# A change to a kernel

A Trainium2 kernel in raw Bass. Each change is traced through the code before it is run; then its result is given, and at the end why.

## The inputs

From the reference program:

~~~python
kernel_name = 'mk_hybrid_d1_jaxref_r8_65fd55'
~~~

The reference program's inputs, by name, type and shape:

~~~text
L0_attn_a_x: float32 [4, 1024, 128]
L0_attn_a_conv_w: float32 [128, 1, 4]
L0_attn_a_conv_b: float32 [128]
L0_attn_a_qk_w: float32 [256, 128]
L0_attn_a_v_w: float32 [256, 128]
L0_attn_a_g_w: float32 [256, 128]
L0_attn_a_g_b: float32 [256]
L0_attn_a_o_w: float32 [128, 256]
L0_attn_a_ln_g: float32 [128]
L0_attn_a_ln_b: float32 [128]
L0_attn_a_freqs: float32 [16, 16]
L0_attn_a_gamma: float32 [16, 1, 1]
L0_attn_b_Wq: float32 [128, 128]
L0_attn_b_Wk: float32 [128, 128]
L0_attn_b_Wv: float32 [128, 128]
L0_attn_b_Wo: float32 [128, 128]
L0_ffn_wqkv: float32 [2, 128, 1536]
L0_ffn_q_scale: float32 [2, 64]
L0_ffn_k_scale: float32 [2, 64]
L0_ffn_wo: float32 [2, 512, 128]
L0_ffn_ln_g: float32 [2, 128]
L0_ffn_ln_b: float32 [2, 128]
L0_ffn_w1: float32 [2, 128, 682]
L0_ffn_b1: float32 [2, 682]
L0_ffn_w2: float32 [2, 341, 128]
L0_ffn_b2: float32 [2, 128]
~~~

## The kernel

This version passes the check below. Parts that the changes do not touch are left out, as marked.

~~~python
import math
from contextlib import ExitStack
import concourse.bass as bass
from concourse import mybir
P = 128
NB, T = 4, 1024
NT = T // P
PAD = 4
EPS = 1e-5
F32 = mybir.dt.float32
BF16 = mybir.dt.bfloat16
ALU = mybir.AluOpType
ACT = mybir.ActivationFunctionType
AX_X = mybir.AxisListType.X
DEPTH = 2
NH, DH = 8, 64
INNER = NH * DH
NPAIR = NH // 2
WIN = 64
WK = P + WIN
HID_DIM = P * 4 * 2 // 3
NHC = 3
# ... lines 23 to 28 left out
CT = 2
TABLES = 1 + 10 * CT + 1
BH, BD = 16, 8
BG = 4
NG = NB * BH // BG
PARTS = 3
KS9 = PARTS * PARTS * BD
VCOLS = 32
RING = 3
# ... lines 38 to 40 left out
class Count:
    def __init__(self, sem, per, credit=0):
        self.sem, self.per, self.credit = sem, per, credit
    def at(self, g, k):
        return g * self.per + (self.credit + k)
def allocators(nc, ctx, prefix):
    def sb(name, shape, dt=F32):
        return ctx.enter_context(nc.sbuf_tensor(prefix + name, shape, dt))
    def ps(name, shape, dt=F32):
        return ctx.enter_context(nc.psum_tensor(prefix + name, shape, dt))
    def sem(name):
        return nc.alloc_semaphore(prefix + name)
# ... lines 53 to 55 left out
        self.keep, self.chunks, self.banks = keep, chunks, banks
        self.dst, self.rs, self.sq = dst, rs, sq
        self.s_centred = sem("n_centred")
        self.s_squared = sem("n_squared")
        self.s_copied = sem("n_copied")
        self.s_var = sem("n_var")
        self.s_ln = sem("n_ln")
        self.s_rstd = sem("n_rstd")
        self.s_out = sem("n_out")
    def tensor(self, pe, source, ready=None):
        for c in range(self.chunks + 1):
            if c < self.chunks:
                if ready:
                    ready(pe, c)
                if c >= 2:
                    pe.wait_ge(self.s_copied, c - 1)
                pe.matmul(self.banks[c % 2][:, :], self.keep["centre"][:, :], source(c),
                          start=True, stop=True).then_inc(self.s_centred, 1)
            if c >= 1:
                v = c - 1
                pe.wait_ge(self.s_squared, v + 1)
                if v >= 2:
                    pe.wait_ge(self.s_ln, v - 1)
                pe.matmul(self.banks[2 + v % 2][:, :], self.keep["mean"][:, :], self.sq[:, v % 2, :],
                          start=True, stop=True).then_inc(self.s_var, 1)
    def scalar(self, act):
        for c in range(self.chunks + 1):
            if c < self.chunks:
                act.wait_ge(self.s_copied, c + 1)
                if c >= 2:
                    act.wait_ge(self.s_var, c - 1)
                act.activation(self.sq[:, c % 2, :], self.dst(c), ACT.Square).then_inc(self.s_squared, 1)
            if c >= 1:
                v = c - 1
                act.wait_ge(self.s_var, v + 1)
                act.activation(self.rs(v), self.banks[2 + v % 2][:, :], ACT.Ln,
                               bias=self.keep["eps"][:, :]).then_inc(self.s_ln, 1)
        for c in range(self.chunks):
            act.wait_ge(self.s_ln, self.chunks)
            act.activation(self.rs(c), self.rs(c), ACT.Exp, scale=-0.5).then_inc(self.s_rstd, 1)
    def vector(self, dve):
        for c in range(self.chunks):
            dve.wait_ge(self.s_centred, c + 1)
            dve.tensor_copy(self.dst(c), self.banks[c % 2][:, :]).then_inc(self.s_copied, 1)
        for c in range(self.chunks):
            dve.wait_ge(self.s_squared, self.chunks)
            dve.wait_ge(self.s_rstd, c + 1)
            dve.tensor_tensor(self.dst(c), self.dst(c), self.rs(c), ALU.mult).then_inc(self.s_out, 1)
def half_columns(buffer, pad=0):
    return lambda c: buffer[:, c // 2, pad + c % 2 * 512:pad + (c % 2 + 1) * 512]
def ffn_stage(nc, d, keep, stage):
    X, ident, identb = keep["X"], keep["ident"], keep["identb"]
    with nc.cleanup_on_exit(), ExitStack() as ctx:
        sb, ps, sem = allocators(nc, ctx, f"ffn{stage}_")
# ... lines 110 to 117 left out
        QS = sb("QS", [P, DEPTH, 2, DH])
        rope = sb("rope", [P, DEPTH, 2, NT, 2, DH])
# ... lines 120 to 125 left out
        T1 = sb("T1", [P, 2, NH, DH])
        T2 = sb("T2", [P, 2, NH, DH])
# ... lines 128 to 132 left out
        NM = sb("NM", [P, 2, 2, NPAIR])
# ... lines 134 to 136 left out
        PT = sb("PT", [P, 2, NPAIR, P])
# ... lines 138 to 143 left out
        s_set, s_qkv, s_qkv1, s_mlp_w, s_wo, s_w2, s_bias, s_folded, s_w1, s_rope, s_rope1, s_scaled, s_zero = (
            sem(n) for n in ("set", "qkv", "qkv1", "mlp_w", "wo", "w2", "bias", "folded", "w1", "rope", "rope1",
                             "rope_scaled", "zero"))
        n_centred, n_squared, n_var, n_ln, n_rstd, n_out = (
            sem(n) for n in ("n_centred", "n_squared", "n_var", "n_ln", "n_rstd", "n_out"))
# ... lines 149 to 152 left out
        turned, qt, kt, v_mm, v_read = (sem(n) for n in ("turned", "qt", "kt", "v_mm", "v_read"))
        scores, negmax, probs, rden, normed = (
# ... lines 155 to 158 left out
        gelu, hid, u, u_edge, sq2, lnvar, rstd, hn, ynext, x_added = (
# ... lines 160 to 168 left out
        def mlp_at(i, phase):
# ... lines 170 to 173 left out
            at, lag = ahead[phase]
            if phase == "w2" and g - lag == LAST - 1:
                at = 2
# ... lines 177 to 252 left out
        def _(pe):
# ... lines 254 to 269 left out
            def fold_bias():
                pe.wait_ge(s_mlp_w, 16 * 3)
                pe.wait_ge(n_ln, EARLY)
                for l in range(DEPTH):
                    for h in range(2):
                        for j in range(NHC):
                            at = (l * 2 + h) * NHC + j
# ... lines 277 to 313 left out
            def score(x):
# ... lines 315 to 321 left out
                for w in range(2):
                    for e in range(2):
                        rows = slice(e * DH, (e + 1) * DH)
# ... lines 325 to 327 left out
                for p in range(NPAIR):
                    for w in range(2):
                        b, low, high = keys(x, w)
                        for e in range(2):
                            rows = slice(e * DH, (e + 1) * DH)
# ... lines 333 to 465 left out
        def _(act):
# ... lines 467 to 484 left out
            def exps(x, e):
# ... lines 486 to 490 left out
                for p in range(NPAIR):
                    last = act.activation(PB[:, x % 2, e, p, :], s_ps[:, e, p * P:(p + 1) * P], ACT.Exp,
                                          bias=NM[:, x % 2, e, p:p + 1],
# ... lines 494 to 501 left out
            for i in STEPS:
                g = mlp_at(i, "gate2")
                if g is not None:
# ... lines 505 to 508 left out
                    for n, j in enumerate((1, 0, 2)):
                        act.wait_ge(gate_mm, 3 * g + n + 1)
                        act.activation(G[:, j, :], mlp_bank(g, 1, j), ACT.Gelu,
                                       bias=B1[:, g // NT, 1, j:j + 1]).then_inc(gelu, 1)
# ... lines 513 to 740 left out
def attn_a_stage(nc, d, keep):
    X, ident = keep["X"], keep["ident"]
    with nc.cleanup_on_exit(), ExitStack() as ctx:
        sb, ps, sem = allocators(nc, ctx, "attn_a_")
        XIN = sb("XIN", [P, NB, T])
        XN = sb("XN", [P, NB, PAD + T])
        Wq, Wv, Wg = sb("Wq", [P, CT, P]), sb("Wv", [P, CT, P]), sb("Wg", [P, CT, P])
# ... lines 748 to 771 left out
        s_gamma, s_pos, s_ident, s_shared, s_w = (sem(n) for n in ("gamma", "pos", "ident", "shared", "w"))
        s_x = [sem(f"x{b}") for b in range(NB)]
        s_set, s_gp, s_tab, s_turns, s_trig, s_sin = (sem(n) for n in ("set", "gp", "tab", "turns", "trig", "sin"))
# ... lines 775 to 777 left out
        xt, xe, n_centred, n_squared, n_var, n_ln, n_rstd, n_out = (
# ... lines 779 to 783 left out
        kcos, v_mm, av, avg, summed, out_ready = (sem(n) for n in ("kcos", "v_mm", "av", "avg", "summed", "out_ready"))
        o_mm, e_squared, e_var, e_ln, e_rstd, e_gained, e_added = (
            sem(n) for n in ("o_mm", "e_squared", "e_var", "e_ln", "e_rstd", "e_gained", "e_added"))
        NCH = NB * T // 512
# ... lines 788 to 942 left out
        def _(act):
# ... lines 944 to 972 left out
            def square(n):
                for h in range(2):
                    act.wait_ge(qk_mm, 2 * n + h + 1)
                    if n >= 2:
                        act.wait_ge(ss_mm, 2 * (n - 2) + h + 1)
                    act.activation(SQ[:, n % 2, h, :], qk_ps[:, h, :], ACT.Square).then_inc(squared, 1)
# ... lines 979 to 1058 left out
        def _(dve):
# ... lines 1060 to 1071 left out
            at = 1
# ... lines 1073 to 1100 left out
            def decays(c):
# ... lines 1102 to 1107 left out
                dve.scalar_tensor_tensor(out=decay[:, c, :], in0=rdecay[:, c, :], scalar=-1.0, in1=decay[:, c, :],
                                         op0=ALU.mult, op1=ALU.mult).then_inc(s_dr, 1)
                dve.wait_ge(s_dr, c + 1)
                dve.scalar_tensor_tensor(out=rdecay[:, c, 1:T], in0=rdecay[:, c, 1:T], scalar=-1.0,
                                         in1=decay1[:, c, 0:T - 1], op0=ALU.mult, op1=ALU.mult).then_inc(s_ratio, 1)
            def norm_out(k):
                dve.wait_ge(n_rstd, k + 1)
                dve.tensor_tensor(XN[:, k // 2, PAD + k % 2 * 512:PAD + (k % 2 + 1) * 512], qk_ps[:, k % 2, :],
                                  nrs[:, k % 2, :], ALU.mult).then_inc(n_out, 1)
            def convolve(b):
                tap = lambda j: XN[:, b, PAD - 3 + j:PAD - 3 + j + T]
                dve.wait_ge(s_tap, b + 1)
                for j in range(3):
                    if j:
                        dve.wait_ge(conv, 3 * b + j)
                    dve.scalar_tensor_tensor(out=XC[:, b, :], in0=tap(j), scalar=cw[:, j:j + 1], in1=XC[:, b, :],
                                             op0=ALU.mult, op1=ALU.add).then_inc(conv, 1)
            def e_output(j):
# ... lines 1126 to 1128 left out
                dve.scalar_tensor_tensor(out=gained[:, :], in0=e_bank(j, 0), scalar=lg[:, 0:1], in1=ers[:, j % 2, :],
                                         op0=ALU.mult, op1=ALU.mult).then_inc(e_gained, 1)
                dve.wait_ge(e_gained, j + 1)
                x = X[:, half(j)]
                dve.scalar_tensor_tensor(out=x, in0=gained[:, :], scalar=lb[:, 0:1], in1=x,
                                         op0=ALU.add, op1=ALU.add).then_inc(e_added, 1)
            angles(0)
            for b in range(NB):
                norm_out(2 * b)
                norm_out(2 * b + 1)
                if b == 0:
                    angles(1)
                    dve.wait_ge(s_w, 16 * N_W)
# ... lines 1142 to 1144 left out
            for w in WINDOWS:
                if w < NU:
# ... lines 1147 to 1156 left out
                    dve.tensor_tensor(A[:, :], cos[:, c, :], Q[:, PAD - 1:PAD - 1 + T], ALU.add).then_inc(kcos, 1)
                if w < NU:
                    dve.wait_ge(kcos, n + 1)
                    dve.wait_ge(v_mm, n + 1)
                    a = A[:, :].rearrange("p (h t) -> p h t", h=2)
                    dve.tensor_tensor(a, v_ps[:, :, :], a, ALU.mult).then_inc(av, 1)
# ... lines 1163 to 1166 left out
                    dve.tensor_tensor(A[:, :], A[:, :], G[:, n % 4, :], ALU.mult).then_inc(avg, 1)
                for j in e_norm_at(w):
                    e_output(j)
                if w < NU:
                    dve.wait_ge(avg, n + 1)
                    dve.wait_ge(s_ratio, c + 1)
                    dve.tensor_tensor_scan(M[:, :], rdecay[:, c, :], A[:, :], 0.0, ALU.mult, ALU.add).then_inc(summed, 1)
# ... lines 1174 to 1176 left out
                    dve.tensor_tensor(OUT[:, b % 2, c, :], M[:, :], Q[:, PAD:PAD + T], ALU.mult).then_inc(out_ready, 1)
# ... lines 1178 to 1180 left out
def wait(eng, sem, value):
    if not isinstance(value, int) or value > 0:
        eng.wait_ge(sem, value)
def attn_b_stage(nc, d, keep):
    X = keep["X"]
# ... lines 1186 to 1198 stand in the diff
        QS = sb("QS", [KS9 + PARTS, RING, BG, T], BF16)
        KS = sb("KS", [KS9 + PARTS, RING, BG, T], BF16)
        NX = sb("NX", [P, 2, 2, BG, NT])
        NM = sb("NM", [P, 2, BG * NT])
        NP = sb("NP", [P, 2, PARTS, BG * NT], BF16)
        NR = sb("NR", [P, 2, BG * NT])
        zeros = sb("zeros", [P, BG * NT])
        MT = sb("MT", [PARTS * BG * NT, 2, P], BF16)
        PT = sb("PT", [P, 2, BG, T])
        OS = sb("OS", [P, 2, T])
        OA, DA = rope[:, 0:2, :], rope[:, 2:4, :]
        s1_ps = [ps(f"s1_{i}", [P, 512]) for i in range(2)]
# ... lines 1211 to 1225 stand in the diff
        s1_mm, s1_read, maxima, parts = sem("s1_mm"), sem("s1_read"), sem("maxima"), sem("parts")
# ... lines 1227 to 1233 stand in the diff
        def max_group(n, slot):
            m = n + 1 if slot < MAX_SPLIT else n + 2
            return m if 0 <= m < NG else None
        def max_units(slot):
            i = MAX_TILES[slot]
            return [(i, c, g, pack) for c in range(i // 4 + 1) for g, pack in max_heads(i, c)]
# ... lines 1240 to 1264 left out
        def last_max(m):
            i, c, g, pack = max_units(MAX_SPLIT - 1)[-1]
# ... lines 1267 to 1314 stand in the diff
                    sp.dma_start(OA[to, b % 2, cols], OS[32 * g:32 * g + BD, n % 2, cols])\
                      .then_inc(s_back[half][n % 2], 16)
                    sp.dma_start(DA[to, b % 2, cols], OS[32 * g + BD:32 * g + 2 * BD, n % 2, cols])\
                      .then_inc(s_back[half][n % 2], 16)
            def rows(m):
# ... lines 1320 to 1359 stand in the diff
                width = hi - lo
                bank = s1_ps[k % 2]
                wait(pe, s1_read, k - 1)
                diagonal = hi == (i + 1) * P
                if diagonal:
                    at = bank[:, 0:pack * width].rearrange("p (q w) -> p q w", q=pack)[:, :, width - P:width]
# ... lines 1366 to 1372 left out
            def turn_unit(m):
# ... lines 1374 to 1376 left out
                pe.matmul(s1_ps[k % 2][0:PARTS * BG * NT, 0:P], NP[:, m % 2, :, :].rearrange("p a i -> p (a i)"),
                          keep["identb"][:, :], start=True, stop=True).then_inc(s1_mm, 1)
            def exp_unit(n, j, g, pack):
                k = s2_at[n, j, g]
                width = T - j * P
# ... lines 1382 to 1387 stand in the diff
                for q in range(0, pack, each):
                    at = bank[:, q * pitch:q * pitch + each * min(pitch, 512)]\
                        .rearrange("p (q w) -> p q w", q=each)[:, :, 0:P]
                    pe.matmul(at, keep["identb"][:, :], causal[:, 1:2, :].broadcast_to([P, each, P]), start=True,
                              stop=True)
                for q in range(pack):
                    for lo in range(0, width, 512):
                        hi = min(width, lo + 512)
                        last = pe.matmul(bank[:, q * pitch + lo:q * pitch + hi],
                                         KS[:, n % RING, g + q, j * P:(j + 1) * P],
                                         QS[:, n % RING, g + q, j * P + lo:j * P + hi], start=lo > 0, stop=True,
# ... lines 1399 to 1404 stand in the diff
                pe.wait_ge(probs, last_exp(n, j) + 1)
                lo, hi = max(j * P, half * 512), (half + 1) * 512
                for g in range(BG):
                    last = pe.matmul(o_ps[half][VCOLS * g:VCOLS * (g + 1), lo - half * 512:512], VQ[:, n % 2, g, j, :],
                                     PT[:, j % 2, g, lo - j * P:hi - j * P], start=(j == 0),
                                     stop=(j == 4 * half + 3), skip_group_check=True)
                last.then_inc(pv, 1)
            def output_unit(b, half):
                k = s1_at["out", b, half]
                wait(pe, s1_read, k - 1)
# ... lines 1415 to 1421 stand in the diff
                    if m is not None and slot == MAX_SPLIT:
                        pe.wait_ge(s_load[m % RING], 16 * LOADS * (m // RING + 1))
                    heads = exp_heads(slot) if 0 <= n < NG else []
                    v, j = (n, slot - 1) if slot else (n - 1, NT - 1)
                    halves = list(range(j // 4, 2)) if 0 <= v < NG else []
                    pieces, done = len(heads) + len(halves), 0
                    def some_maxima(done):
                        for unit in scores[len(scores) * done // pieces:len(scores) * (done + 1) // pieces]:
                            max_unit(m, *unit)
                        return done + 1
                    for k, (g, pack) in enumerate(heads):
                        exp_unit(n, slot, g, pack)
                        done = some_maxima(done)
                        if slot == TURN_SLOT and k == 0 and n + 1 < NG:
                            turn_unit(n + 1)
                        if len(halves) == 2 and k == len(heads) // 2 - 1:
                            value_block(v, j, halves[0])
                            done = some_maxima(done)
                        if halves and k == len(heads) - 1:
                            value_block(v, j, halves[-1])
                            done = some_maxima(done)
                    if not heads:
                        for unit in scores[:1]:
                            max_unit(m, *unit)
                        if slot == TURN_SLOT and n == -1:
# ... lines 1447 to 1471 stand in the diff
                    act.wait_ge(s_back[half][n % 2], 32 * BG * (n // 2))
                act.activation(OS[:, n % 2, half * 512:(half + 1) * 512], o_ps[half][:, :], ACT.Copy)\
                   .then_inc(o_read[half], 1)
            def exp_unit(n, j, g, pack):
# ... lines 1476 to 1482 left out
                act.activation(PT[:, j % 2, g:g + pack, 0:width],
                               s2_ps[k % 2][:, 0:pack * pitch].rearrange("p (q w) -> p q w", q=pack)[:, :, 0:width],
                               ACT.Exp).then_inc(probs, 1)
            for n in range(NG):
                for j in range(NT):
                    for g, pack in exp_heads(j):
# ... lines 1489 to 1533 stand in the diff
                dve.wait_ge(s1_mm, k + 1)
                dve.tensor_reduce(NX[:, m % 2, c, g:g + pack, i],
                                  s1_ps[k % 2][:, 0:pack * (hi - lo)].rearrange("p (q w) -> p q w", q=pack),
# ... lines 1537 to 1544 left out
            def turn_unit(m):
# ... lines 1546 to 1549 left out
                dve.tensor_copy(MT[:, m % 2, :], s1_ps[k % 2][0:PARTS * BG * NT, 0:P]).then_inc(s1_read, 1)
            def denominators(b, lo, hi):
                half = lo // 512
                for i in range(2):
                    dve.wait_ge(s_back[half][i], 32 * BG * (2 * b + 2))
                dve.reciprocal(DA[:, b % 2, lo:hi], DA[:, b % 2, lo:hi]).then_inc(s_rden, 1)
            def scale(b, half):
# ... lines 1557 to 1560 left out
            def output_unit(b, half):
# ... lines 1562 to 1564 left out
                dve.tensor_tensor(x, s1_ps[k % 2][:, :], x, ALU.add).then_inc(s1_read, 1)
# ... lines 1566 to 1596 left out
        @block.gpsimd
        def _(pool):
            pool.memset(zeros[:, :], 0.0).then_inc(s_set, 1)
# ... lines 1600 to 1613 stand in the diff
                    .then_inc(vq, 1)
            def offsets(m):
                i = m % 2
# ... lines 1617 to 1621 left out
                pool.tensor_tensor(part(0), nm, zeros[:, :], ALU.add).then_inc(parts, 1)
                pool.wait_ge(parts, 4 * m + 1)
                pool.tensor_tensor(nr, nm, part(0), ALU.subtract).then_inc(parts, 1)
                pool.wait_ge(parts, 4 * m + 2)
                pool.tensor_tensor(part(1), nr, zeros[:, :], ALU.add).then_inc(parts, 1)
# ... lines 1627 to 1636 stand in the diff
        sb, ps, sem = allocators(nc, ctx, "out_")
        O = sb("O", [P, NB * NT, P])
        bank = [ps(f"bank{i}", [P, 512]) for i in range(4)]
        s_turned, s_copied, s_stored = sem("turned"), sem("copied"), sem("stored")
# ... lines 1641 to 1643 left out
        def _(pe):
            for n in range(N):
                if n >= 4:
                    pe.wait_ge(s_copied, n - 3)
                for i in range(4):
                    at = (4 * n + i) * P
# ... lines 1650 to 1665 left out
def network(nc, d, out):
    part = lambda name: {k[len(name) + 1:]: v for k, v in d.items() if k.startswith(name + "_")}
    shared = part("shared")
    with ExitStack() as ctx:
        sb = lambda name, shape, dt=F32: ctx.enter_context(nc.sbuf_tensor(name, shape, dt))
        keep = {"X": sb("X", [P, NB * T]), "ident": sb("ident", [P, P]), "identb": sb("identb", [P, P], BF16),
                "mean": sb("mean", [P, P]), "centre": sb("centre", [P, P]), "eps": sb("eps", [P, 1])}
# ... lines 1673 to 1690 left out
def xpos_tables(np):
    half = np.arange(0, DH, 2, dtype=np.float32)
# ... lines 1693 to 1696 left out
    scale = base[None, :] ** ((t - T // 2) / (WIN // 2)).astype(np.float64)[:, None]
# ... lines 1698 to 1702 left out
def rope_tables(np):
    dim = np.arange(0, BD, 2, dtype=np.float32)
    inv_freq = np.float32(1.0) / np.float32(10000.0) ** (dim / np.float32(BD))
    angle = (np.arange(T, dtype=np.float32)[None, :] * inv_freq[:, None]).astype(np.float64)
    angle = np.tile(np.repeat(angle, 2, 0), (BH, 1))
    sign = np.where(np.arange(P) % 2, 1.0, -1.0)[:, None]
    cos, sin = np.cos(angle), np.sin(angle) * sign
    s = 1.0 / np.sqrt(np.float64(BD))
    return np.stack([cos * s, sin * s, cos, sin], 1).astype(np.float32)
def kernel(**inputs):
# ... lines 1713 to 1715 left out
    from concourse.bass_utils import run_bass_kernel_spmd
    a = {name[len("L0_"):]: np.ascontiguousarray(value) for name, value in inputs.items()}
    tiles = lambda v: v.reshape(CT, P).T
    column = lambda v: v.reshape(P, 1)
    pairs = np.arange(P) ^ 1
    bf16 = ml_dtypes.bfloat16
    arrays = {
        "shared_ident": np.eye(P, dtype=np.float32),
        "shared_identb": np.eye(P, dtype=np.float32).astype(bf16),
        "shared_mean": np.full((P, P), 1.0 / P, np.float32),
        "shared_centre": (np.eye(P) - 1.0 / P).astype(np.float32),
# ... lines 1727 to 1740 left out
        "attn_a_ln_g": column(a["attn_a_ln_g"]),
        "attn_a_ln_b": column(a["attn_a_ln_b"]),
        "ffn_band": band_masks(np).astype(bf16),
        "ffn_rope": xpos_tables(np),
        "attn_b_causal": causal_masks(np).astype(bf16),
        "attn_b_rope": rope_tables(np),
        "attn_b_ones": np.ones((PARTS, T), np.float32).astype(bf16),
        "attn_b_WqT": a["attn_b_Wq"].T,
        "attn_b_WqpT": a["attn_b_Wq"][pairs].T,
        "attn_b_WkT": a["attn_b_Wk"].T,
        "attn_b_WkpT": a["attn_b_Wk"][pairs].T,
        "attn_b_WvT": a["attn_b_Wv"].T,
        "attn_b_WoT": a["attn_b_Wo"].T,
    }
    chunked = lambda v: np.concatenate([v, np.zeros(v.shape[:-1] + (NHC * HC - HID_DIM,), v.dtype)], -1)\
        .reshape(v.shape[:-1] + (NHC, HC))
# ... lines 1757 to 1774 left out
~~~

## The check

Each version is built for the chip and then run in the instruction-level simulator with its race detector on. The run must end, and the outputs must be finite and agree with the reference within bounds. A version can fail by a data race, a semaphore race, a deadlock, NaN or inf, wrong values, a read of memory that it has not written, or a refusal by the build. The simulator fills memory that was never written with NaN and refuses most reads of bytes that still belong to an earlier tile.

## Change 1, to the kernel above

~~~diff
--- before.py
+++ after.py
@@ -1186,13 +1186,12 @@
     with nc.cleanup_on_exit(), ExitStack() as ctx:
         sb, ps, sem = allocators(nc, ctx, "attn_b_")
         XN = sb("XN", [P, NB, T])
-        XB = sb("XB", [P, T])
+        XE = sb("XE", [P, T])
         W = sb("W", [P, 4, P])
         Wv, Wo = sb("Wv", [P, P]), sb("Wo", [P, P])
         rope = sb("rope", [P, 4, T])
         causal = sb("causal", [P, 2, P], BF16)
-        T1, T2 = sb("T1", [P, T]), sb("T2", [P, T])
-        R = sb("R", [P, T])
+        TA, TB = sb("TA", [P, 2, T]), sb("TB", [P, 2, T])
         RP = sb("RP", [P, 2, PARTS, T], BF16)
         VB = sb("VB", [P, NG, NT, BG, BD])
         VQ = sb("VQ", [P, 2, BG, NT, VCOLS])
@@ -1211,15 +1210,17 @@
         o_ps = [ps(f"o_{i}", [P, 512]) for i in range(2)]
         s2_ps = [ps(f"s2_{i}", [P, 1024]) for i in range(2)]
         qk_dram = nc.dram_tensor("attn_b_qk_parts", (2, PARTS, NB * P, T), BF16, kind="Internal").ap()
-        norm = Norm(sem, keep, NB * T // 512, [o_ps[0], o_ps[1], s1_ps[0], s1_ps[1]], dst=half_columns(XN),
-                    rs=half_columns(PT[:, 0]), sq=T1[:, :].rearrange("p (a t) -> p a t", a=2))
-        s_w, s_set, vq_set = sem("w"), sem("set"), sem("vq_set")
-        count = lambda name, per: Count(sem(name), per)
-        xb, ab_mm, v_mm = count("xb", 1), count("ab_mm", 4), count("v_mm", 1)
-        turned, rsum, p1, r1, p2, p3 = (count("rotated", 4), count("rsum", 2), count("p1", 2), count("r1", 2),
-                                        count("p2", 2), count("p3", 2))
+        n_sq = PT[:, 0, 0, :].rearrange("p (a t) -> p a t", a=2)
+        n_rs = PT[:, 0, 1, :].rearrange("p (a t) -> p a t", a=2)
+        xn_half = half_columns(XN)
+        NCH = NB * T // 512
+        s_wq, s_wk, s_w, s_set, vq_set = sem("wq"), sem("wk"), sem("w"), sem("set"), sem("vq_set")
+        n_centred, n_squared, n_var, n_ln, n_rstd, n_out = (sem("n_centred"), sem("n_squared"), sem("n_var"), sem("n_ln"),
+                                                            sem("n_rstd"), sem("n_out"))
+        ab_mm, v_mm, v_copied = sem("ab_mm"), sem("v_mm"), sem("v_copied")
+        turned, held, rotated = sem("turned"), sem("held"), sem("rotated")
+        rsum, p1, r1, p2, p3 = sem("rsum"), sem("p1"), sem("r1"), sem("p2"), sem("p3")
         s_parts_out = [sem("q_out"), sem("k_out")]
-        v_copied = count("v_copied", 1)
         s_load = [sem(f"load{i}") for i in range(RING)]
         s_rows = [sem(f"rows{i}") for i in range(2)]
         s_back = [[sem(f"back{half}_{i}") for i in range(2)] for half in range(2)]
@@ -1227,7 +1228,8 @@
         s2_mm, probs, pv, vq = sem("s2_mm"), sem("probs"), sem("pv"), sem("vq")
         o_read = [sem("o_read0"), sem("o_read1")]
         s_rden, s_scaled, s_added = sem("rden"), sem("scaled"), sem("added")
-        SETS, LOADS, WLOADS = 3, 6 * BG, 8 + RING
+        SETS, LOADS, WLOADS = 3, 2 * PARTS, 3 + RING
+        PIECES = 9
         def max_heads(i, c):
             pack = BG if (i, c) in ((0, 0), (4, 1)) else 2 if (i, c) in ((1, 0), (5, 1)) else 1
             return [(g, pack) for g in range(0, BG, pack)]
@@ -1267,48 +1269,54 @@
             return s1_at[m, i, c, g]
         def last_exp(n, j):
             return s2_at[n, j, exp_heads(j)[-1][0]]
-        def over_sequences(eng, work):
-            work(0)
-            with eng.Fori(1, NB) as b:
-                work(b)
+        def work_buffers(b, w):
+            if b == 2:
+                return ((XN[:, 0, :], XN[:, 1, :]), (XE[:, :], XN[:, 2, :]))[w]
+            return TA[:, w, :], TB[:, w, :]
+        def first_units():
+            return sum(len(max_units(slot)) for slot in range(NT))
         def chunk_keys(i, c):
             return c * 512, min((c + 1) * 512, (i + 1) * P)
         block = ctx.enter_context(nc.Block())
         @block.sync
         def _(sp):
-            for i, n in enumerate(("WqT", "WqpT", "WkT", "WkpT")):
-                sp.dma_start(W[:, i, :], d[n]).then_inc(s_w, 16)
+            for w, (s, names) in enumerate(((s_wq, ("WqT", "WqpT")), (s_wk, ("WkT", "WkpT")))):
+                for i in range(2):
+                    sp.dma_start(W[:, 2 * w + i, :], d[names[i]]).then_inc(s, 16)
+                    sp.dma_start(rope[:, 2 * w + i, :], d["rope"][:, 2 * w + i, :]).then_inc(s, 16)
             sp.dma_start(Wv[:, :], d["WvT"]).then_inc(s_w, 16)
-            sp.dma_start(rope[:, :, :], d["rope"]).then_inc(s_w, 16)
             sp.dma_start(causal[:, :, :], d["causal"]).then_inc(s_w, 16)
             sp.dma_start(Wo[:, :], d["WoT"]).then_inc(s_w, 16)
             for k in range(RING):
                 sp.dma_start(KS[KS9:KS9 + PARTS, k, :, :], d["ones"].unsqueeze(1).broadcast_to([PARTS, BG, T]))\
                   .then_inc(s_w, 16)
-            def store_parts(b):
-                for w in range(2):
-                    sp.wait_ge(p3.sem, p3.at(b, w + 1))
-                    sp.dma_start(qk_dram[w][:, bass.ds(b * P, P), :].rearrange("a c t -> c a t"), RP[:, w, :, :])\
-                      .then_inc(s_parts_out[w], 16)
-            over_sequences(sp, store_parts)
-            for w in range(2):
-                sp.wait_ge(s_parts_out[w], 16 * NB)
+            def store_parts(b, w):
+                sp.wait_ge(p3, 2 * b + w + 1)
+                sp.dma_start(qk_dram[w][:, b * P:(b + 1) * P, :].rearrange("a c t -> c a t"), RP[:, w, :, :])\
+                  .then_inc(s_parts_out[w], 16)
             def load(m):
-                for g in range(BG):
-                    rows = slice((m * BG + g) * BD, (m * BG + g + 1) * BD)
-                    for a in range(PARTS):
-                        at = slice(a * PARTS * BD, (a + 1) * PARTS * BD)
-                        q = qk_dram[0][a, rows, :].unsqueeze(0).broadcast_to([PARTS, BD, T])
-                        k = qk_dram[1][:, rows, :]
-                        sp.dma_start(QS[at, m % RING, g, :], q).then_inc(s_load[m % RING], 16)
-                        sp.dma_start(KS[at, m % RING, g, :], k).then_inc(s_load[m % RING], 16)
+                rows = slice(m * BG * BD, (m + 1) * BG * BD)
+                sp.wait_ge(s_parts_out[0], 16 * (m // 4 + 1))
+                for a in range(PARTS):
+                    at = slice(a * PARTS * BD, (a + 1) * PARTS * BD)
+                    q = qk_dram[0][a, rows, :].rearrange("(g e) t -> e g t", g=BG)
+                    for c in range(PARTS):
+                        to = slice((a * PARTS + c) * BD, (a * PARTS + c + 1) * BD)
+                        sp.dma_start(QS[to, m % RING, :, :], q).then_inc(s_load[m % RING], 16)
+                sp.wait_ge(s_parts_out[1], 16 * (m // 4 + 1))
+                for a in range(PARTS):
+                    for c in range(PARTS):
+                        to = slice((a * PARTS + c) * BD, (a * PARTS + c + 1) * BD)
+                        k = qk_dram[1][c, rows, :].rearrange("(g e) t -> e g t", g=BG)
+                        sp.dma_start(KS[to, m % RING, :, :], k).then_inc(s_load[m % RING], 16)
             def store_out(n, half):
                 b = n // 4
                 sp.wait_ge(o_read[half], n + 1)
                 if b >= 2:
                     sp.wait_ge(s1_mm, s1_at["out", b - 2, half] + 1)
                 else:
-                    sp.wait_ge(turned.sem, 4 * NB)
+                    sp.wait_ge(turned, 8)
+                    sp.wait_ge(rotated, 4 * (NB - 1))
                 cols = slice(half * 512, (half + 1) * 512)
                 for g in range(BG):
                     to = slice(n % 4 * 32 + g * BD, n % 4 * 32 + (g + 1) * BD)
@@ -1320,40 +1328,96 @@
                 sp.wait_ge(s1_read, s1_at["turn", m] + 1)
                 sp.dma_start(QS[KS9:KS9 + PARTS, m % RING, :, :].rearrange("a g t -> a (g t)"), MT[:, m % 2, :])\
                   .then_inc(s_rows[m % 2], 16)
+            for w in range(2):
+                store_parts(0, w)
             for m in range(RING):
                 load(m)
+            for w in range(2):
+                store_parts(1, w)
             rows(0)
+            for w in range(2):
+                store_parts(2, w)
             for n in range(NG):
                 if n >= 1:
                     store_out(n - 1, 1)
                 if n + 1 < NG:
                     rows(n + 1)
                 store_out(n, 0)
+                if n == 2:
+                    for w in range(2):
+                        store_parts(3, w)
                 if n + RING < NG:
                     sp.wait_ge(s2_mm, last_exp(n, NT - 1) + 1)
                     load(n + RING)
             store_out(NG - 1, 1)
         @block.tensor
         def _(pe):
-            norm.tensor(pe, lambda c: X[:, c * 512:(c + 1) * 512])
-            pe.wait_ge(s_w, 16 * WLOADS)
-            pe.wait_ge(norm.s_out, norm.chunks)
-            def project(b):
-                pe.wait_ge(xb.sem, xb.at(b, 1))
-                for w in range(4):
-                    wait(pe, turned.sem, turned.at(b, w - 1))
+            def centre(c):
+                if c >= 2:
+                    pe.wait_ge(n_out, c - 1)
+                pe.matmul(s1_ps[c % 2][:, :], keep["centre"][:, :], X[:, c * 512:(c + 1) * 512], start=True, stop=True)\
+                  .then_inc(n_centred, 1)
+            def mean(c):
+                pe.wait_ge(n_squared, c + 1)
+                if c >= 2:
+                    pe.wait_ge(n_ln, c - 1)
+                if c >= 4:
+                    pe.wait_ge(v_copied, 2 * (c // 2 - 1))
+                pe.matmul(o_ps[c % 2][:, :], keep["mean"][:, :], n_sq[:, c % 2, :], start=True, stop=True)\
+                  .then_inc(n_var, 1)
+            def product(b, w, i, h):
+                if (i, h) == (0, 0):
+                    pe.wait_ge((s_wq, s_wk)[w], 16 * 4)
+                pe.wait_ge(n_out, 2 * b + h + 1)
+                if (b, w) == (0, 1):
+                    pe.wait_ge(turned, 2 * i + h + 1)
+                elif (b, w) == (1, 0):
+                    pe.wait_ge(turned, 4 + 2 * i + h + 1)
+                elif b:
+                    pe.wait_ge(held, 4 * (b - 1) + 2 * (w - 1) + i + 1)
+                pe.matmul(s2_ps[i][:, h * 512:(h + 1) * 512], W[:, 2 * w + i, :], XN[:, b, h * 512:(h + 1) * 512],
+                          start=True, stop=True).then_inc(ab_mm, 1)
+            def value_product(b):
+                pe.wait_ge(s_w, 16 * WLOADS)
+                pe.wait_ge(n_ln, min(2 * b + 4, NCH))
+                wait(pe, v_copied, 2 * b)
+                for t in range(NT):
+                    last = pe.matmul(o_ps[t // 4][:, t % 4 * P:(t % 4 + 1) * P], XN[:, b, t * P:(t + 1) * P], Wv[:, :],
+                                     start=True, stop=True)
+                last.then_inc(v_mm, 1)
+            def projections(b, w):
+                for i in range(2):
                     for h in range(2):
-                        last = pe.matmul(s2_ps[w % 2][:, h * 512:(h + 1) * 512], W[:, w, :],
-                                         XB[:, h * 512:(h + 1) * 512], start=True, stop=True)
-                    last.then_inc(ab_mm.sem, 1)
-                wait(pe, v_copied.sem, v_copied.at(b, 0))
-                for t in range(NT):
-                    last = pe.matmul(s1_ps[t // 4][:, t % 4 * P:(t % 4 + 1) * P], XB[:, t * P:(t + 1) * P], Wv[:, :],
-                                     start=True, stop=True)
-                last.then_inc(v_mm.sem, 1)
-            over_sequences(pe, project)
-            pe.wait_ge(v_copied.sem, NB)
-            pe.wait_ge(turned.sem, 4 * NB)
+                        product(b, w, i, h)
+            def projection_piece(k):
+                b, k = 2 + k // PIECES, k % PIECES
+                if k < 8:
+                    product(b, k // 4, k // 2 % 2, k % 2)
+                else:
+                    value_product(b)
+            for c in range(2):
+                centre(c)
+            for c in range(2):
+                mean(c)
+            projections(0, 0)
+            for c in range(2, 4):
+                centre(c)
+            projections(0, 1)
+            for c in range(2, 4):
+                mean(c)
+            value_product(0)
+            for c in range(4, 6):
+                centre(c)
+            projections(1, 0)
+            for c in range(4, 6):
+                mean(c)
+            projections(1, 1)
+            for c in range(6, 8):
+                centre(c)
+            value_product(1)
+            for c in range(6, 8):
+                mean(c)
+            pe.wait_ge(n_out, NCH)
             def max_unit(m, i, c, g, pack):
                 k = s1_at[m, i, c, g]
                 lo, hi = chunk_keys(i, c)
@@ -1382,6 +1446,8 @@
                 pitch = T // pack if j < 7 else P
                 bank = s2_ps[k % 2]
                 wait(pe, probs, k - 1)
+                if (n, j, g) == (0, 0, 0):
+                    pe.wait_ge(held, 4 * (NB - 1))
                 if (j, g) == (0, 0):
                     pe.wait_ge(s_rows[n % 2], 16 * (n // 2 + 1))
                 each = max(1, 512 // pitch)
@@ -1399,6 +1465,8 @@
                                          skip_group_check=True)
                 last.then_inc(s2_mm, 1)
             def value_block(n, j, half):
+                if (n, j) == (0, 0):
+                    pe.wait_ge(v_copied, 2 * NB)
                 if j == 0:
                     wait(pe, o_read[half], n)
                     pe.wait_ge(vq, n + 1)
@@ -1415,7 +1483,8 @@
                 pe.wait_ge(s_scaled, 2 * b + half + 1)
                 pe.matmul(s1_ps[k % 2][:, :], Wo[:, :], OA[:, b % 2, half * 512:(half + 1) * 512],
                           start=True, stop=True).then_inc(s1_mm, 1)
-            def step(n):
+            FIRST = first_units() - NT
+            def step(n, first):
                 for slot in range(NT):
                     m = max_group(n, slot)
                     scores = [] if m is None else max_units(slot)
@@ -1447,25 +1516,94 @@
                             turn_unit(0)
                         for unit in scores[1:]:
                             max_unit(m, *unit)
+                            if m == 0:
+                                before, first = first, first + 1
+                                for k in range(2 * PIECES * before // FIRST, 2 * PIECES * first // FIRST):
+                                    projection_piece(k)
                         for half in halves:
                             value_block(v, j, half)
                 for b in range(NB):
                     if n == final_step(b):
                         for half in range(2):
                             output_unit(b, half)
+                return first
+            first = 0
             for n in range(-2, NG + 1):
-                step(n)
+                first = step(n, first)
         @block.scalar
         def _(act):
-            norm.scalar(act)
-            def split(b):
-                for w in range(2):
-                    act.wait_ge(rsum.sem, rsum.at(b, w + 1))
-                    wait(act, s_parts_out[w], 16 * b)
-                    act.activation(RP[:, w, 0, :], R[:, :], ACT.Copy).then_inc(p1.sem, 1)
-                    act.wait_ge(r1.sem, r1.at(b, w + 1))
-                    act.activation(RP[:, w, 1, :], R[:, :], ACT.Copy).then_inc(p2.sem, 1)
-            over_sequences(act, split)
+            act.preload_act_table_set("natural_log_exp_and_others")
+            def square(c):
+                act.wait_ge(n_centred, c + 1)
+                if c >= 2:
+                    act.wait_ge(n_var, c - 1)
+                act.activation(n_sq[:, c % 2, :], s1_ps[c % 2][:, :], ACT.Square).then_inc(n_squared, 1)
+            def rstd(c):
+                act.wait_ge(n_var, c + 1)
+                if c >= 2:
+                    act.wait_ge(n_out, c - 1)
+                act.activation(n_rs[:, c % 2, :], o_ps[c % 2][:, :], ACT.Ln, bias=keep["eps"][:, :]).then_inc(n_ln, 1)
+                act.wait_ge(n_ln, c + 1)
+                act.activation(n_rs[:, c % 2, :], n_rs[:, c % 2, :], ACT.Exp, scale=-0.5).then_inc(n_rstd, 1)
+            def first_part(b, w):
+                act.wait_ge(rsum, 2 * b + w + 1)
+                wait(act, s_parts_out[w], 16 * b)
+                act.activation(RP[:, w, 0, :], work_buffers(b, w)[0], ACT.Copy).then_inc(p1, 1)
+            def second_part(b, w):
+                act.wait_ge(r1, 2 * b + w + 1)
+                act.activation(RP[:, w, 1, :], work_buffers(b, w)[0], ACT.Copy).then_inc(p2, 1)
+            def hold(b, w):
+                if b == 2:
+                    act.wait_ge(v_mm, 2 + w)
+                else:
+                    act.wait_ge(p3, (0 if b == 1 else 2) + w + 1)
+                for i in range(2):
+                    act.wait_ge(ab_mm, 8 * b + 4 * w + 2 * i + 2)
+                    act.activation(work_buffers(b, w)[i], s2_ps[i][:, :], ACT.Copy).then_inc(held, 1)
+            def copy_values(b):
+                act.wait_ge(v_mm, b + 1)
+                for half in range(2):
+                    act.activation(VB[:, 4 * b:4 * b + 4, 4 * half:4 * half + 4, :, :]
+                                   .rearrange("p g t h e -> p t g (h e)"),
+                                   o_ps[half][:, :].rearrange("p (t g x) -> p t g x", t=4, g=BH // BG), ACT.Copy)\
+                       .then_inc(v_copied, 1)
+            for c in range(2):
+                square(c)
+            for c in range(2):
+                rstd(c)
+            first_part(0, 0)
+            for c in range(2, 4):
+                square(c)
+            for c in range(2, 4):
+                rstd(c)
+            first_part(0, 1)
+            for w in range(2):
+                second_part(0, w)
+            copy_values(0)
+            for c in range(4, 6):
+                square(c)
+            for c in range(4, 6):
+                rstd(c)
+            hold(1, 0)
+            hold(1, 1)
+            for c in range(6, 8):
+                square(c)
+            copy_values(1)
+            for c in range(6, 8):
+                rstd(c)
+            hold(2, 0)
+            for w in range(2):
+                first_part(1, w)
+            copy_values(2)
+            hold(2, 1)
+            for w in range(2):
+                second_part(1, w)
+            for w in range(2):
+                hold(3, w)
+            copy_values(3)
+            for w in range(2):
+                first_part(2, w)
+            act.wait_ge(n_out, NCH)
             def copy_out(n, half):
                 act.wait_ge(pv, pv_at[n, 4 * half + 3, half] + 1)
                 if n >= 2:
@@ -1489,45 +1627,53 @@
                         exp_unit(n, j, g, pack)
                         if (j, g) == (1, 0) and n >= 1:
                             copy_out(n - 1, 1)
+                        if (n, j, g) == (0, 1, 1):
+                            for w in range(2):
+                                second_part(2, w)
+                        if (n, j, g) == (1, 1, 1):
+                            for w in range(2):
+                                first_part(3, w)
+                        if (n, j, g) == (1, 7, 0):
+                            for w in range(2):
+                                second_part(3, w)
                         if (j, g) == (5, 0):
                             copy_out(n, 0)
             copy_out(NG - 1, 1)
         @block.vector
         def _(dve):
             dve.memset(NX[:, :, 1, :, 0:4], 3e38).then_inc(s_set, 1)
-            norm.vector(dve)
-            dve.wait_ge(s_w, 16 * WLOADS)
+            def normed(c):
+                dve.wait_ge(n_rstd, c + 1)
+                dve.tensor_tensor(xn_half(c), s1_ps[c % 2][:, :], n_rs[:, c % 2, :], ALU.mult).then_inc(n_out, 1)
+            def turn_and_add(w):
+                dve.wait_ge((s_wq, s_wk)[w], 16 * 4)
+                for i, dst in enumerate((TA, TB)):
+                    for h in range(2):
+                        half = slice(h * 512, (h + 1) * 512)
+                        dve.wait_ge(ab_mm, 4 * w + 2 * i + h + 1)
+                        dve.tensor_tensor(dst[:, w, half], s2_ps[i][:, half], rope[:, 2 * w + i, half], ALU.mult)\
+                           .then_inc(turned, 1)
+                dve.wait_ge(turned, 4 * w + 4)
+                dve.tensor_tensor(TA[:, w, :], TA[:, w, :], TB[:, w, :], ALU.add).then_inc(rsum, 1)
+            def remainder(w):
+                dve.wait_ge(p1, w + 1)
+                dve.wait_ge(rsum, w + 1)
+                dve.tensor_tensor(TA[:, w, :], TA[:, w, :], RP[:, w, 0, :], ALU.subtract).then_inc(r1, 1)
+            def third_part(w):
+                dve.wait_ge(p2, w + 1)
+                dve.wait_ge(r1, w + 1)
+                dve.tensor_tensor(RP[:, w, 2, :], TA[:, w, :], RP[:, w, 1, :], ALU.subtract).then_inc(p3, 1)
+            for c in range(2):
+                normed(c)
+            for w in range(2):
+                turn_and_add(w)
+            for w in range(2):
+                remainder(w)
+            for w in range(2):
+                third_part(w)
+            for c in range(2, NCH):
+                normed(c)
             dve.wait_ge(s_set, SETS)
-            def rotate(b):
-                for w in range(2):
-                    if w == 0:
-                        wait(dve, p3.sem, p3.at(b, 0))
-                    for i, dst in enumerate((T1, T2)):
-                        dve.wait_ge(ab_mm.sem, ab_mm.at(b, 2 * w + i + 1))
-                        wait(dve, rsum.sem, rsum.at(b, w))
-                        for h in range(2):
-                            half = slice(h * 512, (h + 1) * 512)
-                            last = dve.tensor_tensor(dst[:, half], s2_ps[i][:, half], rope[:, 2 * w + i, half], ALU.mult)
-                        last.then_inc(turned.sem, 1)
-                    dve.wait_ge(turned.sem, turned.at(b, 2 * w + 2))
-                    wait(dve, p3.sem, p3.at(b, w))
-                    dve.tensor_tensor(R[:, :], T1[:, :], T2[:, :], ALU.add).then_inc(rsum.sem, 1)
-                    dve.wait_ge(p1.sem, p1.at(b, w + 1))
-                    dve.wait_ge(rsum.sem, rsum.at(b, w + 1))
-                    dve.tensor_tensor(R[:, :], R[:, :], RP[:, w, 0, :], ALU.subtract).then_inc(r1.sem, 1)
-                    dve.wait_ge(p2.sem, p2.at(b, w + 1))
-                    dve.wait_ge(r1.sem, r1.at(b, w + 1))
-                    dve.tensor_tensor(RP[:, w, 2, :], R[:, :], RP[:, w, 1, :], ALU.subtract).then_inc(p3.sem, 1)
-                dve.wait_ge(v_mm.sem, v_mm.at(b, 1))
-                for g in range(BH // BG):
-                    for half in range(2):
-                        v = s1_ps[half][:, :].rearrange("p (t g h e) -> p t g h e", t=4, g=BH // BG, h=BG)[:, :, g]
-                        last = dve.tensor_copy(
-                            VB[:, bass.ds(b * (BH // BG) + g, 1), 4 * half:4 * half + 4, :, :]
-                            .rearrange("p a t h e -> p (a t) h e"), v)
-                last.then_inc(v_copied.sem, 1)
-            over_sequences(dve, rotate)
-            dve.wait_ge(v_copied.sem, NB)
             def max_unit(m, i, c, g, pack):
                 k = s1_at[m, i, c, g]
                 lo, hi = chunk_keys(i, c)
@@ -1600,14 +1746,32 @@
             pool.memset(VQ[:, :, :, :, :], 0.0).then_inc(vq_set, 1)
             pool.wait_ge(vq_set, 1)
             pool.memset(VQ[:, :, :, :, BD:2 * BD], 1.0).then_inc(s_set, 1)
-            pool.wait_ge(norm.s_out, norm.chunks)
-            def fetch(b):
-                wait(pool, v_mm.sem, v_mm.at(b, 0))
-                pool.tensor_copy(XB[:, :], XN[:, bass.ds(b, 1), :].rearrange("p a t -> p (a t)")).then_inc(xb.sem, 1)
-            over_sequences(pool, fetch)
             pool.wait_ge(s_set, SETS)
-            pool.wait_ge(v_copied.sem, NB)
+            def turn_and_add(b, w):
+                pool.wait_ge((s_wq, s_wk)[w], 16 * 4)
+                k = 4 * (b - 1) + 2 * w
+                for i, at in enumerate(work_buffers(b, w)):
+                    pool.wait_ge(held, k + i + 1)
+                    pool.tensor_tensor(at, at, rope[:, 2 * w + i, :], ALU.mult).then_inc(rotated, 1)
+                a, c = work_buffers(b, w)
+                pool.wait_ge(rotated, k + 2)
+                pool.tensor_tensor(a, a, c, ALU.add).then_inc(rsum, 1)
+            def remainder(b, w):
+                at = work_buffers(b, w)[0]
+                pool.wait_ge(p1, 2 * b + w + 1)
+                pool.wait_ge(rsum, 2 * b + w + 1)
+                pool.tensor_tensor(at, at, RP[:, w, 0, :], ALU.subtract).then_inc(r1, 1)
+            def third_part(b, w):
+                pool.wait_ge(p2, 2 * b + w + 1)
+                pool.wait_ge(r1, 2 * b + w + 1)
+                pool.tensor_tensor(RP[:, w, 2, :], work_buffers(b, w)[0], RP[:, w, 1, :], ALU.subtract).then_inc(p3, 1)
+            def parts_of(b):
+                for w in range(2):
+                    remainder(b, w)
+                for w in range(2):
+                    third_part(b, w)
             def values(m):
+                pool.wait_ge(v_copied, 2 * (m // 4 + 1))
                 if m >= 2:
                     pool.wait_ge(pv, pv_at[m - 2, NT - 1, 1] + 1)
                 pool.tensor_copy(VQ[:, m % 2, :, :, 0:BD].rearrange("p h t e -> p t h e"), VB[:, m, :, :, :])\
@@ -1627,10 +1791,22 @@
                 pool.wait_ge(parts, 4 * m + 3)
                 pool.tensor_tensor(part(2), nr, part(1), ALU.subtract).then_inc(parts, 1)
             values(0)
+            for w in range(2):
+                turn_and_add(1, w)
+            parts_of(1)
+            for w in range(2):
+                turn_and_add(2, w)
             for m in range(NG):
                 offsets(m)
                 if m + 1 < NG:
                     values(m + 1)
+                if m == 0:
+                    parts_of(2)
+                if m == 1:
+                    for w in range(2):
+                        turn_and_add(3, w)
+                if m == 2:
+                    parts_of(3)
 def output_stage(nc, out, keep):
     X, ident = keep["X"], keep["ident"]
     with nc.cleanup_on_exit(), ExitStack() as ctx:
~~~

### Trace

1. Hunks in order.
   - Buffers: `XB`, `T1`, `T2`, `R` become `XE`, `TA`, `TB`.
   - Norm is opened out: `n_sq` and `n_rs` lie in `PT[:, 0, 0]` and `PT[:, 0, 1]`; PSUM is `s1_ps` (centred) and `o_ps` (mean).
   - `Count` objects become plain semaphores, with `s_wq`/`s_wk` split from `s_w`. `LOADS` becomes `2 * PARTS`, `WLOADS` `3 + RING`.
   - SP: `load` is re-cut and the stores interleaved. PE: projections of b=2,3 are spread over the maxima of group 0.
   - ACT gains `hold`, `copy_values` and the parts. DVE keeps b=0. Pool takes rotation of b=1..3.

2. Norm banks. `centre(c)` waits `n_out >= c - 1`, so `normed(c-2)`, the last reader of `s1_ps[c % 2]`, is done. `square(c)` and `normed(c)` read one bank from two engines, but `n_rstd` chains through `n_var` and `n_squared`. `n_sq` reuse closes on `act.wait_ge(n_var, c - 1)`, `n_rs` reuse on `n_out >= c - 1`.

3. `o_ps` is shared by means and values. `value_product(0)` waits `n_ln >= 4`: Ln 0..3 have read it. `mean(4)` waits `v_copied >= 2`, `mean(6)` waits 4. `value_product(1)` waits `n_ln >= 6` and `v_copied >= 2`; b=2 has 8 and 4, b=3 8 and 6. Every reader precedes its next writer.

4. `s2_ps` across projections. `(0,1)` waits `turned` 1..4; `(1,0)` waits 5..8. Then `held`: `(1,1)` waits 1,2; `(2,0)` 3,4; `(2,1)` 5,6; `(3,0)` 7,8; `(3,1)` 9,10. `hold` raises them in that order, after `ab_mm` 10, 12, 14, 16 and so on. `exp_unit(0,0,0)` waits `held >= 12`.

5. Does `hold` overwrite live bytes? `hold(1,w)` waits `p3 >= w + 1`, so `TA`'s last reader is done. `hold(2,0)` writes `XN[:, 0]`, `XN[:, 1]` after `v_mm >= 2`; PE runs projections of b=0,1 before `value_product(1)`, and matmuls complete in order. `hold(2,1)` writes `XN[:, 2]` after `v_mm >= 3`. `hold(3,w)` waits `p3` 3 and 4. These close.

6. Weight counts. `s_wq` gets two weights and two rope slices: 64 = `16 * 4`. `s_w` gets Wv, causal, Wo and three ones rows: `3 + RING` = 6. Both waits demand every increment there is.

7. Load count, by hand. `load(m)` runs `a` over 3 and `c` over 3 for `QS`: 9 DMAs. The second nest gives 9 for `KS`. Each carries `.then_inc(s_load[m % RING], 16)`: 18 DMAs, 288 per load. The old one issued 4·3·2 = 24, matching `6 * BG`. The new constant is `LOADS = 2 * PARTS` = 6.

8. Who waits? `pe.wait_ge(s_load[m % RING], 16 * LOADS * (m // RING + 1))`: for m=0 that is 96 of 288, for m=3 192 of 576. For m=3 even the 288 left by load(0) already exceeds 192, so the wait demands nothing of load(3).

9. Can 96 be met by different increments? The 9 Q DMAs are issued with no wait between them, so several are in flight on one semaphore. The Trainium skill's DMA page says completion is not FIFO per issuing engine and that an intermediate value does not tell which bytes landed, and it warns against in-flight DMAs sharing a semaphore in just this way. Any mixture of six DMAs' worth of increments can satisfy the wait, and twelve DMAs' increments remain unordered with it.

10. What follows the wait? `max_unit(0, ...)` on PE reads group 0's q and k in `QS`/`KS`; its matmul lines are left out, but `exp_unit` shows such operands: `KS[:, n % RING, g + q, ...]`. Another path would be `s_parts_out`, but it covers only the store to DRAM. SP never waits on `s_load` in the printed lines. So the K rows also race with their reads.

11. Progress at the start. PE reaches `mean(2)` after `projections(0,1)`; ACT's `square(2)` needs only `first_part(0,0)`, which needs `rsum` 1 from DVE. `copy_values(1)` precedes `rstd(6)`, matching PE's `value_product(1)` before `mean(6)`. No cycle there.

12. Progress later: `second_part(3, w)` sits on ACT after `exp_unit(1,7,0)` and waits `r1 >= 7`, which is Pool's `remainder(3,0)`. Pool issues it in `parts_of(3)` at m=2, after `values(3)`, which waits `pv_at[1, NT - 1, 1] + 1`. That increment is PE's `value_block(1, 7, 1)`, in step 2 slot 0 at `k == len(heads) - 1`.

13. Can PE get there? At slot 0 width is 1024 and an `s2_ps` tile holds 1024, so pack is 1 and there are four heads. With K the index of the last unit of (1,7), `(2,0,2)` is K+3 and waits `probs >= K + 2`, which needs ACT's exponential of `(2,0,0)`. ACT stands in `second_part(3,0)` before it. PE waits for ACT, ACT for Pool, Pool for PE: a cycle. Were (1,7) split in more units, ACT would stop even earlier.

14. The neighbouring insertions. `second_part(2)` at `(0,1,1)` needs `parts_of(2)` after `values(1)`, which has no `pv` wait. `first_part(3)` at `(1,1,1)` needs `values(2)` and so `value_block(0,7,1)`, issued in step 1 slot 0 with its exponentials already passed by ACT. Neither hangs.

15. Output overwrite of rope: `OA` and `DA` alias `rope`; `store_out` waits `turned >= 8` and `rotated >= 12`, all multiplications that read rope. That closes.

16. Weighing. Two faults stand. The short `LOADS` wait is met in step -2, before any maxima; the ACT, Pool and PE cycle is met only in step 2. The first is a wait at 96 that many subsets of 18 unordered DMA increments can meet, with the data race on `QS`/`KS` behind it. A detector that takes whatever has landed as ordered would go on to the hang. The forecast is a semaphore race at `s_load`, with the data race and the hang as alternatives.

Verdict before the run: it fails with a semaphore race (chance of passing: 3 in 100).

### Result

The version failed with a semaphore race.

~~~text
SemaphoreRace: PE (I-11996) waits for semaphore $124 attn_b_load0 >= 96, which can be met by SP (I-11171) (incremented it to 16), SP (I-11172) (incremented it to 32), SP (I-11173) (incremented it to 48), SP (I-11174) (incremented it to 64), SP (I-11175) (incremented it to 80), SP (I-11176) (incremented it to 96) and also by SP (I-11184) (incremented it to 208), SP (I-11185) (incremented it to 224), SP (I-11186) (incremented it to 240), SP (I-11187) (incremented it to 256), SP (I-11188) (incremented it to 272), SP (I-11189) (incremented it to 288): on hardware the wait may pass after either.
~~~

## Trying a fix

Steps 7 to 9 found it: `LOADS` is 6, so PE waits for `attn_b_load0` at 96, while SP's increments end at 288, 18 DMAs of 16. The constant must be 18. Steps 12 and 13 found the later hang at `(1, 7, 0)`, mended by moving it.

~~~diff
--- before.py
+++ after.py
@@ -1229,5 +1229,5 @@
         o_read = [sem("o_read0"), sem("o_read1")]
         s_rden, s_scaled, s_added = sem("rden"), sem("scaled"), sem("added")
-        SETS, LOADS, WLOADS = 3, 2 * PARTS, 3 + RING
+        SETS, LOADS, WLOADS = 3, 2 * PARTS * PARTS, 3 + RING
         PIECES = 9
         def max_heads(i, c):
@@ -1634,5 +1634,5 @@
                             for w in range(2):
                                 first_part(3, w)
-                        if (n, j, g) == (1, 7, 0):
+                        if (n, j, g) == (2, 1, 1):
                             for w in range(2):
                                 second_part(3, w)
~~~

Each load wait now demands all 288 increments per turn of its slot, and the next load into that slot follows group completion. At `(2, 1, 1)` PE has passed `value_block(1, 7, 1)`, so Pool can finish `values(3)` and `remainder(3, w)`. The risk is a turn of group 3 before that point, since `offsets(3)` follows `parts_of(3)`; the same position already serves `second_part(2, w)` in step 0. Other hidden races in this large change remain possible. Chance of passing: 84 in 100.

The patched version passed the check.

The pass confirms that a wait for all 18 copies closes the race at `s_load`, and that `second_part(3, w)` at `(2, 1, 1)` does not hang. It does not prove the second hunk alone: no run had the new `LOADS` with the old place. The patch cures the fault: the wait again takes every increment of the load, as it did before change 1. The patched version was not run on a chip. The forecast's safety of that place rests on left-out `TURN_SLOT` and `exp_heads`.

## Why change 1 failed

The rule that decides the case comes from the message: one wait may be met by different increments. The Trainium skill's DMA page agrees, since completion is not FIFO per issuing engine. Before change 1, 4 × 3 × 2 = 24 copies stood against `6 * BG` = 24, so the wait took every increment.

A chip would be harmed: PE could read `QS`/`KS` rows before their copies land. No run showed wrong values. That the maxima read these rows is inferred, since their matmul lines are left out.

The trace in hindsight. The forecast was right, by the reported cause. Steps 7 to 9 decided it. One false phrase, step 11: `square(2)` "needs only `first_part(0,0)`". It also waits `n_centred >= 3` and `n_var >= 1`; no cycle follows from these. Step 1 is loose too: ACT does not gain the parts, since the old `split` already wrote `RP[:, w, 0, :]` and `RP[:, w, 1, :]` there; nothing rests on it.

The second fault, steps 12 and 13, was not run: the failing version stopped earlier. By the printed lines it likely hangs. It rests on `exp_heads`, which is left out; the pack of 1 was inferred from the 1024 columns of `s2_ps`. The patched version lacks it: `second_part(3, w)` moves to `(2, 1, 1)`, after the exponentials of slot 0 that PE needs before `value_block(1, 7, 1)`. Its pass agrees with steps 12 and 13 but does not test them.

To carry over. When a change re-cuts the DMAs behind one semaphore, recount the increments issued against the waiter's constant: a wait for fewer than all in flight can be met by different copies.
